# A change to a kernel

A Trainium2 kernel in raw Bass. Each change is traced through the code before it is run; then its result is given, and at the end why.

## The inputs

From the reference program:

~~~python
kernel_name = 'mk_adj_resnorm_d2_adj_r2_3f2e95'
~~~

The reference program's inputs, by name, type and shape:

~~~text
x: float32 [64, 128, 384]
adj: float32 [64, 128, 128]
L0_gnn_Wl: float32 [2, 384, 384]
L0_gnn_bl: float32 [2, 384]
L0_gnn_Ws: float32 [2, 384, 384]
L0_gnn_bs: float32 [2, 384]
L0_gnn_Wr: float32 [2, 384, 384]
L0_gnn_br: float32 [2, 384]
L0_gnn_ln_w: float32 [2, 384]
L0_gnn_ln_b: float32 [2, 384]
L1_gnn_wq: float32 [384, 384]
L1_gnn_bq: float32 [384]
L1_gnn_wk: float32 [384, 384]
L1_gnn_bk: float32 [384]
L1_gnn_wv: float32 [384, 384]
L1_gnn_bv: float32 [384]
L1_gnn_wo: float32 [384, 384]
L1_gnn_bo: float32 [384]
L1_gnn_w1: float32 [384, 1536]
L1_gnn_b1: float32 [1536]
L1_gnn_w2: float32 [1536, 384]
L1_gnn_b2: float32 [384]
L1_gnn_alpha1: float32 [384]
L1_gnn_gamma1: float32 [384]
L1_gnn_alpha2: float32 [384]
L1_gnn_gamma2: float32 [384]
~~~

## The kernel

This version passes the check below. Parts that the changes do not touch are left out, as marked.

~~~python
from contextlib import ExitStack
import concourse.bass as bass
from concourse import mybir
ALU = mybir.AluOpType
ACT = mybir.ActivationFunctionType
AX = mybir.AxisListType
F32 = mybir.dt.float32
F32R = mybir.dt.float32r
def phase_graph_conv(nc, ident, exponent, x_ring, x1_out, s_free, s_x1_in, x, adj, w_gcn, rows_gcn, x1, w_attn, w_split, n_batch, S, D, H):
    KC = D // 128
    N_LAYER = 2
    LN_EPS_GCN = 1e-12
# ... lines 13 to 15 left out
    RING = 4
    L, R, SELF = 0, 1, 2
    GAIN, SHIFT = 3, 4
    with ExitStack() as ctx:
        def sb(name, shape, dt=F32):
            return ctx.enter_context(nc.sbuf_tensor(name, shape, dt))
        def sem(name):
            return ctx.enter_context(nc.semaphore(name))
# ... lines 24 to 27 left out
        rows = [sb(f"a_rows{l}", [128, 5, D]) for l in range(N_LAYER)]
        x_in = x_ring
        adj_in = [sb(f"a_adj_in{s}", [128, S]) for s in range(RING)]
# ... lines 31 to 41 left out
        attn = sb("a_attn", [128, 2, S])
# ... lines 43 to 76 left out
        s_whi = sem("s_whi")
        s_wlo = [[sem(f"s_wlo{l}{m}") for m in range(3)] for l in range(N_LAYER)]
        s_in = [sem(f"s_in{s}") for s in range(RING)]
        s_t = sem("s_t")
# ... lines 81 to 112 left out
        s_o = sem("s_o")
        s_y = sem("s_y")
# ... lines 115 to 127 left out
        def wait(eng, s, value):
            if not isinstance(value, int) or value > 0:
                eng.wait_ge(s, value)
        def steps(eng, half):
            for t in range(RING):
                half(0, t, 0)
                if t > 0:
                    half(0, t, 1)
            with eng.Fori(0, n_batch // RING - 2) as i:
                for off in range(RING, 2 * RING):
                    half(i, off, 0)
                    half(i, off, 1)
            for t in range(n_batch - RING, n_batch):
                half(t // RING, t % RING, 0)
                half(t // RING, t % RING, 1)
            half(n_batch // RING, n_batch % RING, 1)
        def buffers_free(n):
            return 1 if isinstance(n, int) and n == 1 else n - 1
        def three_passes(eng, out, a, b, start, stop):
            a_hi, a_lo = a
            b_hi, b_lo = b
            eng.matmul(out, a_hi, b_hi, start=start, stop=False)
            eng.matmul(out, a_hi, b_lo, start=False, stop=False)
            return eng.matmul(out, a_lo, b_hi, start=False, stop=stop)
        def flat(ap):
            return ap.rearrange("p a b -> p (a b)")
# ... lines 154 to 175 left out
        with nc.Block() as block:
# ... lines 177 to 496 left out
            def _(pe):
# ... lines 498 to 511 left out
                def half(i, off, layer):
# ... lines 513 to 553 left out
                    for a in range(2):
                        mm = pe.transpose(p_aT[:, a * 128:(a + 1) * 128], attn[:, a, :], ident[:, :])
                    mm.then_inc(s_aT, 1)
# ... lines 557 to 560 left out
                    if first:
# ... lines 562 to 565 left out
                    pe.wait_ge(s_hr_lo, q + 1)
                    pe.wait_ge(s_aT_lo, q + 1)
                    wait(pe, s_ctx_s, q - 1)
                    three_passes(pe, p_ctx[par][:, 0:D], (aT_hi[:, 0, :], aT_lo[:, 0, :]), (hl_hi[:, :], hl_lo[:, :]),
                                 True, False)
# ... lines 571 to 577 stand in the diff
    NCH = H * HP // 128
    GB = 4
    NT = GB * S
    RMS_EPS = 1e-6
    SCALE = float(DH) ** -0.5
    XR = 4
    PERIOD = 2 * GB
    with ExitStack() as ctx:
        def sb(name, shape, dt=F32):
            return ctx.enter_context(nc.sbuf_tensor(name, shape, dt))
        def sem(name):
            return ctx.enter_context(nc.semaphore(name))
        (wq_hi, wq_lo), (wk_hi, wk_lo), (wv_hi, wv_lo), (wo_hi, wo_lo) = w_split
        w1_hi, w1_lo = w1_split
        b_qk = sb("b_b_qk", [128, 2, NCH])
        rows = sb("b_rows", [128, 4, D])
        w1_raw = [sb(f"b_w1_raw{s}", [128, NT]) for s in range(2)]
        x_in = x_ring
        x_res = [sb(f"b_x_res{s}", [128, D]) for s in range(2)]
        x_bo = [sb(f"b_x_bo{s}", [128, D]) for s in range(2)]
        adj_in = [sb(f"b_adj_in{p}", [128, GB, S]) for p in range(2)]
        xT_hi = [sb(f"b_xT_hi{p}", [128, KC, NT], F32R) for p in range(2)]
        xT_lo = [sb(f"b_xT_lo{p}", [128, KC, NT], F32R) for p in range(2)]
        q_sb, k_sb = ([sb(f"b_{a}{p}", [128, NT]) for p in range(2)] for a in "qk")
        v_sb = [sb(f"b_v{p}", [128, GB, D]) for p in range(2)]
        prob = [sb(f"b_prob{p}", [128, 2, GB, S]) for p in range(2)]
        neg_max = [sb(f"b_neg_max{p}", [128, 2 * GB]) for p in range(2)]
        row_sum = [sb(f"b_row_sum{p}", [128, 2, GB]) for p in range(2)]
        r_sum = [sb(f"b_r_sum{p}", [128, 2, GB]) for p in range(2)]
        pT_sb = sb("b_pT_sb", [128, 2 * GB, S])
        context = [sb(f"b_context{p}", [128, GB, D]) for p in range(2)]
        cT_hi = sb("b_cT_hi", [128, KC * 128], F32R)
        cT_lo = sb("b_cT_lo", [128, KC * 128], F32R)
        y = [sb(f"b_y{s}", [128, D]) for s in range(2)]
        square = sb("b_square", [128, D])
        sum_sq = [sb(f"b_sum_sq{s}", [128, 1]) for s in range(2)]
# ... lines 614 to 620 stand in the diff
        p_pT = ctx.enter_context(nc.psum_tensor("b_p_pT", [128, 2 * GB, S], F32))
        p_c = ctx.enter_context(nc.psum_tensor("b_p_c", [128, 512], F32))
        p_m = ctx.enter_context(nc.psum_tensor("b_p_m", [128, 512], F32))
        s_const = sem("b_s_const")
        s_small = sem("b_s_small")
        s_wload = [sem(f"b_s_wload{s}") for s in range(2)]
        s_whi, s_wlo = sem("b_s_whi"), sem("b_s_wlo")
        s_x = s_x1_in
        s_xr = [sem(f"b_s_xr{s}") for s in range(2)]
        s_adj = [sem(f"b_s_adj{p}") for p in range(2)]
        s_t, s_t_hi, s_t_lo = sem("b_s_t"), sem("b_s_t_hi"), sem("b_s_t_lo")
        s_q, s_q_sb = sem("b_s_q"), sem("b_s_q_sb")
        s_k, s_k_sb = sem("b_s_k"), sem("b_s_k_sb")
        s_v, s_v_sb = sem("b_s_v"), sem("b_s_v_sb")
        s_sc = sem("b_s_sc")
        s_logit = sem("b_s_logit")
        s_max = sem("b_s_max")
        s_exp = sem("b_s_exp")
        s_rsum = sem("b_s_rsum")
        s_pT, s_pT_sb = sem("b_s_pT"), sem("b_s_pT_sb")
        s_c = sem("b_s_c")
        s_cn = sem("b_s_cn")
        s_cT, s_cT_hi, s_cT_lo = sem("b_s_cT"), sem("b_s_cT_hi"), sem("b_s_cT_lo")
        s_o = sem("b_s_o")
# ... lines 645 to 651 stand in the diff
                self.static = isinstance(i, int)
                self.no = i * PERIOD + off
                self.exists = not self.static or 0 <= self.no < n_batch
                self.sub = off % GB
                self.par = (off // GB) % 2
                self.odd = off % 2
            def plus(self, d):
                return Item(self.i, self.off + d)
            def over(self, m):
                return self.i * (PERIOD // m) + self.off // m
        def wait(eng, s, value):
            if not isinstance(value, int) or value > 0:
                eng.wait_ge(s, value)
        def flat(ap):
            return ap.rearrange("p a b -> p (a b)")
        def t_bank(j):
            if j.static and j.no < 5:
# ... lines 669 to 681 stand in the diff
            b_hi, b_lo = b
            eng.matmul(out, a_hi, b_hi, start=start, stop=False)
            eng.matmul(out, a_hi, b_lo, start=False, stop=False)
            return eng.matmul(out, a_lo, b_hi, start=False, stop=stop)
        COLS = w1.shape[2] // NT
        N_PIECE = KC * COLS
        def w1_piece(j):
            k, c = divmod(j, COLS)
            c = slice(c * NT, (c + 1) * NT)
            return w1[k][:, c], w1_hi[:, k, c], w1_lo[:, k, c]
        def piece_at(n):
            j = n.no - (n_batch - PERIOD) if n.static else -1
            return j if 0 <= j < N_PIECE else None
# ... lines 695 to 707 stand in the diff
                    j = n.plus(7)
                    if j.exists and not (j.static and j.no < XR):
                        wait(sp, s_t, j.no - XR + 1)
                        sp.dma_start(x_in[j.off % XR][:, :], x1[j.no]).then_inc(s_x[j.off % XR], 16)
                    j = n.plus(5)
                    if j.exists and not (j.static and j.no < GB):
                        wait(sp, s_logit, j.no * 2 - 2 * (GB + j.sub))
                        sp.dma_start(adj_in[j.par][:, j.sub, :], adj[j.no]).then_inc(s_adj[j.par], 16)
                    j = n.plus(-4)
                    if j.exists:
                        wait(sp, s_xbo, j.no - 1)
                        sp.dma_start(x_res[j.odd][:, :], x1[j.no]).then_inc(s_xr[j.odd], 16)
                    j = n.plus(-7)
# ... lines 721 to 726 stand in the diff
                            wait(sp, s_wlo, j - 1)
# ... lines 728 to 736 stand in the diff
                pool.wait_ge(s_small, 16 * 5)
                def step(n):
                    j = n.plus(-5)
                    if j.exists:
                        pool.wait_ge(s_xr[j.odd], j.over(2) * 16 + 16)
                        wait(pool, s_y, j.no - 1)
                        pool.tensor_tensor(x_bo[j.odd][:, :], x_res[j.odd][:, :], rows[:, 0, :],
                                           ALU.add).then_inc(s_xbo, 1)
                    j = n.plus(-6)
                    if j.exists:
                        pool.wait_ge(s_ms, j.no + 1)
                        pool.tensor_tensor(r_rms[:, :], mean_sq[:, :], exponent[:, :], ALU.pow).then_inc(s_rms, 1)
# ... lines 749 to 755 stand in the diff
                    act.wait_ge(s_max, n.no * 2 + (h + 1))
                    if h == 0:
                        wait(act, s_rsum, n.no - 1)
                    for b in range(GB):
                        e = act.activation(prob[n.odd][:, h, b, :], prob[n.odd][:, h, b, :], ACT.Exp,
# ... lines 761 to 766 stand in the diff
                        act.wait_ge(s_t, j.no + 1)
                        act.activation(xT_hi[j.par][:, :, j.sub * S:(j.sub + 1) * S],
                                       t_bank(j)[:, 0:D].rearrange("p (k n) -> p k n", k=KC), ACT.Copy).then_inc(s_t_hi, 1)
                    j = n.plus(-1)
                    if j.exists:
                        act.wait_ge(s_pT, j.no + 1)
                        act.activation(flat(pT_sb[:, :, :]), flat(p_pT[:, :, :]), ACT.Copy).then_inc(s_pT_sb, 1)
# ... lines 774 to 776 left out
                    if j.exists:
                        act.wait_ge(s_cT, j.no + 1)
                        act.activation(cT_hi[:, :], p_m[:, 0:D], ACT.Copy).then_inc(s_cT_hi, 1)
                    j = n.plus(1)
                    if j.exists:
                        if j.static and j.no == 0:
                            act.wait_ge(s_small, 16 * 5)
                        act.wait_ge(s_q, j.no + 1)
                        act.activation(q_sb[j.odd][:, :], p_q[:, :], ACT.Identity,
                                       bias=b_qk[:, 0, j.sub:j.sub + 1]).then_inc(s_q_sb, 1)
                    if n.exists:
                        exps(n, 1).then_inc(s_exp, 1)
                    j = n.plus(1)
                    if j.exists:
                        act.wait_ge(s_k, j.no + 1)
                        act.activation(k_sb[j.odd][:, :], p_k[:, :], ACT.Identity,
# ... lines 793 to 809 stand in the diff
                        if j.static and j.no == 0:
                            dve.wait_ge(s_small, 16 * 5)
                        dve.wait_ge(s_v, j.no + 1)
                        dve.tensor_tensor(v_sb[j.par][:, j.sub, :], p_m[:, 0:D], rows[:, 3, :], ALU.add).then_inc(s_v_sb, 1)
                    if n.exists:
                        dve.wait_ge(s_adj[n.par], n.over(PERIOD) * (16 * GB) + 16 * GB)
                        wait(dve, s_pT, n.no - 1)
                        for h in range(2):
                            dve.wait_ge(s_sc, n.no * 2 + (h + 1))
                            dve.scalar_tensor_tensor(out=flat(prob[n.odd][:, h, :, :]), in0=flat(p_s[:, h, :, :]), scalar=SCALE,
                                                     in1=flat(adj_in[n.par][:, :, :]), op0=ALU.mult, op1=ALU.add)\
                               .then_inc(s_logit, 1)
                            dve.wait_ge(s_logit, n.no * 2 + (h + 1))
                            dve.tensor_reduce(neg_max[n.odd][:, h * GB:(h + 1) * GB], prob[n.odd][:, h, :, :], AX.X, ALU.max,
                                              negate=True).then_inc(s_max, 1)
                    j = n.plus(5)
                    if j.exists:
                        dve.wait_ge(s_t_hi, j.no + 1)
                        c = slice(j.sub * S, (j.sub + 1) * S)
                        dve.tensor_tensor(xT_lo[j.par][:, :, c], t_bank(j)[:, 0:D].rearrange("p (k n) -> p k n", k=KC),
                                          xT_hi[j.par][:, :, c].bitcast(F32), ALU.subtract).then_inc(s_t_lo, 1)
                    j = n.plus(-1)
                    if j.exists:
                        dve.wait_ge(s_exp, j.no + 1)
                        dve.reciprocal(flat(r_sum[j.odd][:, :, :]), flat(row_sum[j.odd][:, :, :])).then_inc(s_rsum, 1)
                    j = n.plus(-2)
                    if j.exists:
                        dve.wait_ge(s_c, j.no + 1)
                        wait(dve, s_rsum, j.no + 1)
                        for h in range(2):
                            head = 2 * j.sub + h
                            c = dve.tensor_tensor(context[j.par][:, :, head * DH:(head + 1) * DH],
                                                  p_c[:, h * GB * DH:(h + 1) * GB * DH].rearrange("p (b d) -> p b d", b=GB),
                                                  r_sum[j.odd][:, h, :].unsqueeze(2).broadcast_to([128, GB, DH]), ALU.mult)
                        c.then_inc(s_cn, 1)
                    j = n.plus(-5)
                    if j.exists:
                        dve.wait_ge(s_cT_hi, j.no + 1)
# ... lines 848 to 871 stand in the diff
                    c = slice(j.sub * 128, (j.sub + 1) * 128)
                    for k in range(KC):
                        mm = three_passes(pe, out[:, :], (hi[:, k, c], lo[:, k, c]),
                                          (xT_hi[j.par][:, k, :], xT_lo[j.par][:, k, :]), k == 0, k == KC - 1)
                    return mm
                def step(n):
                    if n.exists:
                        pe.wait_ge(s_q_sb, n.no + 1)
                        pe.wait_ge(s_k_sb, n.no + 1)
                        wait(pe, s_logit, n.no * 2)
                        for h in range(2):
                            r = slice(h * HP, h * HP + DH)
                            for b in range(GB):
                                c = slice(b * S, (b + 1) * S)
                                mm = pe.matmul(p_s[:, h, b, :], q_sb[n.odd][r, c], k_sb[n.odd][r, c], start=True, stop=True)
                            if h == 0:
                                mm.then_inc(s_sc, 1)
                        mm.then_inc(s_sc, 1)
                    j = n.plus(5)
                    if j.exists:
# ... lines 892 to 896 left out
                        for k in range(KC):
                            mm = pe.transpose(t_bank(j)[:, k * 128:(k + 1) * 128], x_in[j.off % XR][:, k * 128:(k + 1) * 128],
# ... lines 899 to 901 left out
                    if j.exists:
                        pe.wait_ge(s_exp, j.no + 1)
                        wait(pe, s_pT_sb, j.no)
                        for h in range(2):
                            for b in range(GB):
                                mm = pe.transpose(p_pT[:, h * GB + b, :], prob[j.odd][:, h, b, :], ident[:, :])
# ... lines 908 to 914 left out
                    if j.exists:
# ... lines 916 to 921 left out
                        for k in range(KC):
                            mm = pe.transpose(p_m[:, k * 128:(k + 1) * 128],
# ... lines 924 to 930 left out
                    if j.exists:
                        pe.wait_ge(s_cT_lo, j.no + 1)
                        for k in range(KC):
                            c = slice(k * 128, (k + 1) * 128)
                            mm = three_passes(pe, p_m[:, 0:D], (cT_hi[:, c], cT_lo[:, c]),
# ... lines 936 to 938 left out
                    if j.exists:
                        pe.wait_ge(s_pT_sb, j.no + 1)
                        pe.wait_ge(s_v_sb, j.no - j.sub + GB)
                        wait(pe, s_cn, j.no)
                        for h in range(2):
                            head = 2 * j.sub + h
                            d = slice(head * DH, (head + 1) * DH)
                            for b in range(GB):
                                i = h * GB + b
                                mm = pe.matmul(p_c[:, i * DH:(i + 1) * DH], pT_sb[:, i, :], v_sb[j.par][:, b, d],
                                               start=True, stop=True)
                        mm.then_inc(s_c, 1)
                    j = n.plus(3)
                    if j.exists:
                        pe.wait_ge(s_t_lo, j.no + 1)
                        if n.plus(-5).exists:
                            pe.wait_ge(s_y, n.plus(-5).no + 1)
                        elif n.plus(5).static and n.plus(5).no < 5:
                            wait(pe, s_v_sb, j.no)
                        elif n.plus(5).exists:
                            pe.wait_ge(s_t_lo, n.plus(5).no + 1)
                        for k in range(KC):
                            c = slice(j.sub * S, (j.sub + 1) * S)
                            mm = three_passes(pe, p_m[:, 0:D], (xT_hi[j.par][:, k, c], xT_lo[j.par][:, k, c]),
# ... lines 963 to 969 stand in the diff
    NG = n_batch // GB
    NT = GB * S
    RMS_EPS = 1e-6
    LN_EPS = 1e-5
    T_STEP = {2: 0, 4: 1, 6: 2, 8: 3}
    with ExitStack() as ctx:
        def sb(name, shape, dt=F32):
            return ctx.enter_context(nc.sbuf_tensor(name, shape, dt))
        def sem(name):
            return ctx.enter_context(nc.semaphore(name))
        w1_hi, w1_lo = w1_split
# ... lines 981 to 984 left out
        rows = sb("c_rows", [128, 3, D])
        x2_in = [sb(f"c_x2_in{p}", [128, GB, D]) for p in range(2)]
        x1_in = [sb(f"c_x1_in{p}", [128, GB, D]) for p in range(2)]
        xT_hi = [sb(f"c_xT_hi{p}", [128, KC, NT], F32R) for p in range(2)]
        xT_lo = [sb(f"c_xT_lo{p}", [128, KC, NT], F32R) for p in range(2)]
# ... lines 990 to 993 left out
        square = sb("c_square", [128, D])
        sum_sq = [sb(f"c_sum_sq{b}", [128, 1]) for b in range(GB)]
        mean_sq = [sb(f"c_mean_sq{b}", [128, 1]) for b in range(GB)]
        r_rms = [sb(f"c_r_rms{b}", [128, 1]) for b in range(GB)]
# ... lines 998 to 1004 left out
        def bank(name):
            return ctx.enter_context(nc.psum_tensor(name, [128, 512], F32))
# ... lines 1007 to 1009 left out
        s_small = sem("c_s_small")
        s_wload = [sem(f"c_s_wload{k}") for k in range(KC)]
        s_whi = sem("c_s_whi")
        s_wlo = sem("c_s_wlo")
        s_wlo_pool = sem("c_s_wlo_pool")
        s_x2 = [sem(f"c_s_x2_{p}") for p in range(2)]
        s_x1 = [sem(f"c_s_x1_{p}") for p in range(2)]
        s_t = sem("c_s_t")
# ... lines 1018 to 1027 left out
        s_y = sem("c_s_y")
        s_sq = sem("c_s_sq")
        s_ms = sem("c_s_ms")
        s_rms = sem("c_s_rms")
        s_z = sem("c_s_z")
# ... lines 1033 to 1037 left out
        s_o = sem("c_s_o")
        s_store = [sem(f"c_s_store{b}") for b in range(GB)]
        def wait(eng, s, value):
            if not isinstance(value, int) or value > 0:
                eng.wait_ge(s, value)
# ... lines 1043 to 1048 left out
        def is_last(i, p):
            return isinstance(i, int) and 2 * i + p == NG - 1
        def is_first(i, p):
            return isinstance(i, int) and 2 * i + p == 0
        def all_groups(eng, group):
            for p in range(2):
                group(0, p)
            with eng.Fori(1, NG // 2 - 1) as i:
# ... lines 1057 to 1060 left out
        x1_v = x1.rearrange("(g b) s d -> g s b d", b=GB)
        x2_v = x2.rearrange("(g b) s d -> g s b d", b=GB)
        W_PARTS = [tuple(half[:, k * (FC // KC):(k + 1) * (FC // KC), :].rearrange("p c n -> p (c n)")
                         for half in (w2_hi, w2_lo)) for k in range(KC)]
        def t_bank(b, first):
            return p_f2[b] if first else p_T
# ... lines 1067 to 1077 stand in the diff
                        wait(sp, s_y, batches(i, p, 0))
                        wait(sp, s_xb, batches(i, p, 0))
                        sp.dma_start(x2_in[1 - p][:, :, :], x2_v[groups(i, p) + 1]).then_inc(s_x2[1 - p], 16)
                        wait(sp, s_sum, batches(i, p, 0))
                        sp.dma_start(x1_in[1 - p][:, :, :], x1_v[groups(i, p) + 1]).then_inc(s_x1[1 - p], 16)
                    if not is_first(i, p):
                        for b in range(GB):
                            n = i * (2 * GB) + (p * GB + b - GB)
                            sp.wait_ge(s_o, n + 1)
                            sp.dma_start(out[n], o_out[b][:, :]).then_inc(s_store[b], 16)
                all_groups(sp, group)
                for b in range(GB):
                    n = n_batch - GB + b
                    sp.wait_ge(s_o, n + 1)
                    sp.dma_start(out[n], o_out[b][:, :]).then_inc(s_store[b], 16)
                for b in range(GB):
                    sp.wait_ge(s_store[b], 16 * NG)
            @block.gpsimd
            def _(pool):
                for k in range(1, KC):
                    hi, lo = W_PARTS[k]
                    pool.wait_ge(s_whi, k + 1)
# ... lines 1100 to 1118 left out
                def group(i, p):
                    if not is_first(i, p):
                        finals(i, p)
                    for b in range(GB):
                        pool.wait_ge(s_x2[p], i * 16 + 16)
                        pool.wait_ge(s_t, batches(i, p, b) + 1)
                        pool.tensor_tensor(x2_in[p][:, b, :], x2_in[p][:, b, :], rows[:, 0, :], ALU.add).then_inc(s_xb, 1)
                    for b in range(GB):
                        pool.wait_ge(s_x1[p], i * 16 + 16)
                        pool.tensor_tensor(x1_in[p][:, b, :], x1_in[p][:, b, :], rows[:, 2, :], ALU.add).then_inc(s_xg, 1)
# ... lines 1129 to 1131 left out
            def _(act):
                def transposed_hi(i, p, b, first=False):
                    act.wait_ge(s_t, batches(i, p, b) + 1)
                    act.activation(xT_hi[p % 2][:, :, b * S:(b + 1) * S],
                                   t_bank(b, first)[:, 0:D].rearrange("p (k n) -> p k n", k=KC),
# ... lines 1137 to 1143 stand in the diff
                weights_hi(0)
                def silu(n, par, f):
                    act.wait_ge(s_f1, n + 1)
                    wait(act, s_hid_lo, n)
                    act.activation(hid[:, :], p_f1[par][:, :], ACT.Silu, bias=b1_col[:, f:f + 1]).then_inc(s_silu, 1)
                def squares(i, p):
                    for b in range(GB):
                        n = batches(i, p, b)
                        act.wait_ge(s_y, n + 1)
                        wait(act, s_sq, n)
                        act.activation(square[:, :], y[b][:, :], ACT.Square,
# ... lines 1155 to 1160 stand in the diff
                    for f in range(FC):
                        if not (is_last(i, p) and f == FC - 1):
                            silu(chunks(i, p, f) + 1, (f + 1) % 2, (f + 1) % FC)
                        if f in T_STEP and not is_last(i, p):
                            transposed_hi(i, p + 1, T_STEP[f])
                        if f == 0 and not is_first(i, p):
                            squares(i, p - 1)
                all_groups(act, group)
                squares(NG // 2, -1)
            @block.vector
            def _(dve):
                def transposed_lo(i, p, b, first=False):
                    dve.wait_ge(s_t_hi, batches(i, p, b) + 1)
                    dve.tensor_tensor(xT_lo[p % 2][:, :, b * S:(b + 1) * S],
                                      t_bank(b, first)[:, 0:D].rearrange("p (k n) -> p k n", k=KC),
                                      xT_hi[p % 2][:, :, b * S:(b + 1) * S].bitcast(F32), ALU.subtract).then_inc(s_t_lo, 1)
                for b in range(GB):
                    transposed_lo(0, 0, b, True)
# ... lines 1179 to 1185 stand in the diff
                    dve.tensor_copy(hid_hi[par][:, :], hid[:, :]).then_inc(s_hid_hi, 1)
                    dve.wait_ge(s_hid_hi, n + 1)
                    dve.tensor_tensor(hid_lo[par][:, :], hid[:, :], hid_hi[par][:, :].bitcast(F32),
                                      ALU.subtract).then_inc(s_hid_lo, 1)
                def sums(i, p):
                    for b in range(GB):
# ... lines 1192 to 1195 left out
                        else:
                            dve.wait_ge(s_hid_used, chunks(i, p, FC))
                        dve.tensor_tensor(y[b][:, :], p_f2[b][:, 0:D], x2_in[p][:, b, :], ALU.add).then_inc(s_y, 1)
                def mean_square(n, b):
                    dve.wait_ge(s_sq, n + 1)
# ... lines 1201 to 1206 stand in the diff
                def statistics(n, b):
                    dve.wait_ge(s_sum, n + 1)
                    dve.bn_stats(stats[:, :], z[b][:, :]).then_inc(s_stats, 1)
                    dve.wait_ge(s_stats, n + 1)
# ... lines 1211 to 1213 left out
                    dve.tensor_scalar(var_eps[b][:, :], mv[b][:, 1:2], LN_EPS, None, ALU.add).then_inc(s_var, 1)
                def normalise(n, b, stores):
                    dve.wait_ge(s_rstd, n + 1)
                    wait(dve, s_store[b], stores)
                    dve.tensor_scalar(o_out[b][:, :], z[b][:, :], mv[b][:, 0:1], rstd[b][:, 0:1],
                                      ALU.subtract, ALU.mult).then_inc(s_o, 1)
                def finals(i, p, f):
                    for piece, lag in ((mean_square, 1), (scale_rms, 2), (statistics, 4)):
# ... lines 1222 to 1234 left out
                            finals(i, p, f)
                    sums(i, p)
                all_groups(dve, group)
                for f in range(FC):
                    finals(NG // 2, 0, f)
# ... lines 1240 to 1251 stand in the diff
                    c = slice(f * 128, (f + 1) * 128)
                    for k in range(KC):
                        pe.matmul(p_f1[par][:, :], w1_hi[:, k, c], xT_hi[p][:, k, :], start=(k == 0), stop=False)
                        pe.matmul(p_f1[par][:, :], w1_hi[:, k, c], xT_lo[p][:, k, :], start=False, stop=False)
                        mm = pe.matmul(p_f1[par][:, :], w1_lo[:, k, c], xT_hi[p][:, k, :], start=False, stop=(k == KC - 1))
                    mm.then_inc(s_f1, 1)
                def out_product(i, p, f):
                    n = chunks(i, p, f)
                    par = f % 2
                    pe.wait_ge(s_hid_lo, n + 1)
                    if is_first(i, p) and f % (FC // KC) == 0:
                        part = f // (FC // KC)
                        pe.wait_ge(s_wlo if part == 0 else s_wlo_pool, max(part, 1))
                    for b in range(GB):
                        if f == 0:
                            wait(pe, s_y, batches(i, p, b) - (GB - 1))
                        c = slice(b * S, (b + 1) * S)
                        pe.matmul(p_f2[b][:, 0:D], hid_hi[par][:, c], w2_hi[:, f, :], start=(f == 0), stop=False)
                        pe.matmul(p_f2[b][:, 0:D], hid_hi[par][:, c], w2_lo[:, f, :], start=False, stop=False)
                        mm = pe.matmul(p_f2[b][:, 0:D], hid_lo[par][:, c], w2_hi[:, f, :], start=False, stop=(f == FC - 1))
                        if b == GB - 1:
                            mm.then_inc(s_hid_used, 1)
# ... lines 1274 to 1291 left out
def make_constants(nc, ident, exponent):
    with nc.semaphore("k_s_const") as s_const, nc.Block() as block:
        @block.gpsimd
        def _(pool):
            pool.memset(ident[:, :], 0.0).then_inc(s_const, 1)
            pool.memset(exponent[:, :], -0.5)
            pool.wait_ge(s_const, 1)
            pool.affine_select(out=ident[:, :], in_=ident[:, :], compare_op=ALU.not_equal, fill=1.0,
                               base=0, pattern=[[-1, 128]], channel_multiplier=1)
def graph_stack_kernel(nc, x, adj, w_gcn, rows_gcn, w_attn, bqk, rows_at, w1, b1, w2, rows_ff, out):
    n_batch, S, D = x.shape
    F = b1.shape[0] * b1.shape[1]
    H = 2 * bqk.shape[3]
    KC = D // 128
    HP = 64
    x1 = nc.dram_tensor("x1_scratch", (n_batch, S, D), F32, kind="Internal").ap()
    x2 = nc.dram_tensor("x2_scratch", (n_batch, S, D), F32, kind="Internal").ap()
    with ExitStack() as ctx:
        def parts(name, cols, to):
            return [to.enter_context(nc.sbuf_tensor(f"{name}_{part}", [128, KC, cols], F32R)) for part in ("hi", "lo")]
        ident = ctx.enter_context(nc.sbuf_tensor("k_ident", [128, 128], F32))
        exponent = ctx.enter_context(nc.sbuf_tensor("k_exponent", [128, 1], F32))
# ... lines 1314 to 1330 stand in the diff
    P, D, F, H, L = 128, 384, 1536, 8, 2
    KC, FC = D // P, F // P
    a = {n: _np.asarray(v) for n, v in t.items()}
    def every_partition(*rows):
        stacked = _np.stack(rows)
        return _np.broadcast_to(stacked, (P, *stacked.shape))
    w = _np.stack([a['L0_gnn_Wl'], a['L0_gnn_Wr'], a['L0_gnn_Ws']], 1)
    w_gcn = w.transpose(0, 1, 3, 2).reshape(L, 3, KC, P, D).transpose(0, 1, 3, 2, 4).reshape(L, 3, P, KC * D)
    rows_gcn = _np.stack([a['L0_gnn_bl'], a['L0_gnn_br'], a['L0_gnn_bs'], a['L0_gnn_ln_w'], a['L0_gnn_ln_b']], 1)
    return {
        'x': a['x'],
        'adj': a['adj'],
        'w_gcn': w_gcn,
        'rows_gcn': _np.broadcast_to(rows_gcn[:, None], (L, P, 5, D)),
        'w_attn': _np.stack([a[f'L1_gnn_w{m}'] for m in 'qkvo']).reshape(4, KC, P, D).transpose(0, 2, 1, 3).reshape(4, P, KC * D),
        'bqk': _np.stack([a['L1_gnn_bq'], a['L1_gnn_bk']]).reshape(2, H // 2, 2, D // H).transpose(0, 2, 3, 1),
# ... lines 1347 to 1370 left out
~~~

## The check

Each version is built for the chip and then run in the instruction-level simulator with its race detector on. The run must end, and the outputs must be finite and agree with the reference within bounds. A version can fail by a data race, a semaphore race, a deadlock, NaN or inf, wrong values, a read of memory that it has not written, or a refusal by the build. The simulator fills memory that was never written with NaN and refuses most reads of bytes that still belong to an earlier tile. The race detector takes semaphore waits and drains, with what follows from them, as order. Queue order serves between TensorE's matmuls and transposes, except in the row-tile case below; on another engine it does not order a compute instruction's write after an earlier compute instruction's read, whatever the distance. It also counts as data races, when nothing orders them, two engines on one PSUM bank and 32-partition quadrant, reads included; two matmuls from different row tiles of one tiling mode into one bank and quadrant; and two Pool instructions in which different Q7 cores both read or both write the same 16 partitions, the cores being counted from each operand's start partition. A wait on an engine's compute instruction covers its earlier compute instructions. Most reads of SBUF or PSUM bytes last written under another tensor's name are refused, padding included.

## Change 1, to the kernel above

~~~diff
--- before.py
+++ after.py
@@ -571,7 +571,7 @@
                     three_passes(pe, p_ctx[par][:, 0:D], (aT_hi[:, 1, :], aT_lo[:, 1, :]), (hr_hi[:, :], hr_lo[:, :]),
                                  False, True).then_inc(s_ctx, 1)
                 steps(pe, half)
-def phase_attention(nc, ident, exponent, x_ring, s_x1_in, x1_stores, x1, adj, w_split, bqk, rows_at, x2, w1, w1_split, n_batch, S, D, H):
+def phase_attention(nc, ident, exponent, x_ring, x2_out, s_x1_in, x1_stores, s_x2_in, s_store, x1, adj, w_split, bqk, rows_at, x2, w1, w1_split, n_batch, S, D, H):
     KC = D // 128
     DH = D // H
     HP = 64
@@ -614,7 +614,6 @@
         mean_sq = sb("b_mean_sq", [128, 1])
         r_rms = sb("b_r_rms", [128, 1])
         z = sb("b_z", [128, D])
-        x2_out = [sb(f"b_x2_out{s}", [128, D]) for s in range(2)]
         p_q = ctx.enter_context(nc.psum_tensor("b_p_q", [128, NT], F32))
         p_k = ctx.enter_context(nc.psum_tensor("b_p_k", [128, NT], F32))
         p_s = ctx.enter_context(nc.psum_tensor("b_p_s", [128, 2, GB, S], F32))
@@ -645,7 +644,6 @@
         s_xbo = sem("b_s_xbo")
         s_y, s_sq, s_ms, s_rms = sem("b_s_y"), sem("b_s_sq"), sem("b_s_ms"), sem("b_s_rms")
         s_z, s_x2 = sem("b_s_z"), sem("b_s_x2")
-        s_store = [sem(f"b_s_store{s}") for s in range(2)]
         class Item:
             def __init__(self, i, off):
                 self.i, self.off = i, off
@@ -669,13 +667,18 @@
                 return (p_c, flat(p_pT[:, 0:GB, :]), flat(p_pT[:, GB:2 * GB, :]), flat(p_s[:, 0, :, :]), p_c)[j.no]
             return p_m
         LEAD, TAIL = 5, 7
-        def steps(eng, step):
+        last_group = [n_batch - GB + b for b in range(GB)]
+        cT_banks = (p_m, p_q, p_k, flat(p_s[:, 0, :, :]))
+        o_banks = (flat(p_s[:, 1, :, :]), flat(p_pT[:, 0:GB, :]), flat(p_pT[:, GB:2 * GB, :]), p_c)
+        cT_par = n_batch // GB % 2
+        last_cT = [(xT_hi[cT_par][:, :, b * S:(b + 1) * S], xT_lo[cT_par][:, :, b * S:(b + 1) * S]) for b in range(GB)]
+        def steps(eng, step, tail=1):
             for n in range(-LEAD, PERIOD):
                 step(Item(0, n))
             with eng.Fori(1, n_batch // PERIOD - 1) as i:
                 for off in range(PERIOD):
                     step(Item(i, off))
-            for n in range(n_batch - PERIOD, n_batch + TAIL):
+            for n in range(n_batch - PERIOD, n_batch + tail):
                 step(Item(0, n))
         def three_passes(eng, out, a, b, start, stop):
             a_hi, a_lo = a
@@ -695,13 +698,13 @@
         with nc.Block() as block:
             @block.sync
             def _(sp):
-                for b in range(GB):
-                    sp.dma_start(adj_in[0][:, b, :], adj[b]).then_inc(s_adj[0], 16)
+                sp.dma_start(rows[:, :, :], rows_at).then_inc(s_small, 16)
                 sp.wait_ge(s_const, 1)
                 for a in range(2):
                     for h in range(2):
                         sp.dma_start(b_qk[h * HP:h * HP + DH, a, :], bqk[a, h]).then_inc(s_small, 16)
-                sp.dma_start(rows[:, :, :], rows_at).then_inc(s_small, 16)
+                for b in range(GB):
+                    sp.dma_start(adj_in[0][:, b, :], adj[b]).then_inc(s_adj[0], 16)
                 for s, value in x1_stores:
                     sp.wait_ge(s, value)
                 def step(n):
@@ -721,6 +724,10 @@
                     if j.exists:
                         sp.wait_ge(s_x2, j.no + 1)
                         sp.dma_start(x2[j.no], x2_out[j.odd][:, :]).then_inc(s_store[j.odd], 16)
+                    if n.static and 0 <= n.no - n_batch < XR:
+                        sp.wait_ge(s_store[n.odd], 16)
+                        sp.wait_ge(s_t, n_batch)
+                        sp.dma_start(x_in[n.no % XR][:, :], x2[n.no % XR]).then_inc(s_x2_in, 16)
                     pieces = (0, 1) if piece_at(n) == 0 else (piece_at(n.plus(1)),)
                     for j in pieces:
                         if j is not None:
@@ -728,9 +735,7 @@
                             sp.dma_start(w1_raw[j % 2][:, :], w1_piece(j)[0]).then_inc(s_wload[j % 2], 16)
                 for m in range(-7, -LEAD):
                     step(Item(0, m))
-                steps(sp, step)
-                for s in range(2):
-                    sp.wait_ge(s_store[s], 16 * (n_batch // 2))
+                steps(sp, step, TAIL)
             @block.gpsimd
             def _(pool):
                 pool.memset(b_qk[:, :, :], 0.0).then_inc(s_const, 1)
@@ -749,7 +754,7 @@
                         pool.wait_ge(s_z, j.no + 1)
                         wait(pool, s_store[j.odd], j.over(2) * 16)
                         pool.tensor_tensor(x2_out[j.odd][:, :], z[:, :], rows[:, 2, :], ALU.add).then_inc(s_x2, 1)
-                steps(pool, step)
+                steps(pool, step, TAIL)
             @block.scalar
             def _(act):
                 def exps(n, h):
@@ -761,6 +766,11 @@
                                            bias=neg_max[n.odd][:, h * GB + b:h * GB + b + 1],
                                            accum_out=row_sum[n.odd][:, h, b:b + 1])
                     return e
+                def squares(j):
+                    act.wait_ge(s_y, j.no + 1)
+                    wait(act, s_sq, j.no)
+                    act.activation(square[:, :], y[j.odd][:, :], ACT.Square,
+                                   accum_out=sum_sq[j.odd][:, 0:1]).then_inc(s_sq, 1)
                 def step(n):
                     j = n.plus(5)
                     if j.exists:
@@ -793,17 +803,38 @@
                                        bias=b_qk[:, 1, j.sub:j.sub + 1]).then_inc(s_k_sb, 1)
                     j = n.plus(-5)
                     if j.exists:
-                        act.wait_ge(s_y, j.no + 1)
-                        wait(act, s_sq, j.no)
-                        act.activation(square[:, :], y[j.odd][:, :], ACT.Square,
-                                       accum_out=sum_sq[j.odd][:, 0:1]).then_inc(s_sq, 1)
+                        squares(j)
                     j = piece_at(n)
                     if j is not None:
                         act.wait_ge(s_wload[j % 2], 16 * (j // 2 + 1))
                         act.activation(w1_piece(j)[1], w1_raw[j % 2][:, :], ACT.Copy).then_inc(s_whi, 1)
                 steps(act, step)
+                for b, j in enumerate(last_group):
+                    act.wait_ge(s_cT, j + 1)
+                    act.activation(last_cT[b][0], cT_banks[b][:, 0:D].rearrange("p (k n) -> p k n", k=KC),
+                                   ACT.Copy).then_inc(s_cT_hi, 1)
+                for j in last_group:
+                    squares(Item(0, j))
             @block.vector
             def _(dve):
+                def mean_square(j):
+                    dve.wait_ge(s_sq, j.no + 1)
+                    dve.tensor_scalar(mean_sq[:, :], sum_sq[j.odd][:, :], 1.0 / D, RMS_EPS,
+                                      ALU.mult, ALU.add).then_inc(s_ms, 1)
+                def scale_rms(j):
+                    dve.wait_ge(s_rms, j.no + 1)
+                    wait(dve, s_x2, j.no)
+                    dve.scalar_tensor_tensor(out=z[:, :], in0=y[j.odd][:, :], scalar=r_rms[:, 0:1], in1=rows[:, 1, :],
+                                             op0=ALU.mult, op1=ALU.mult).then_inc(s_z, 1)
+                def residual_sum(j, product):
+                    dve.wait_ge(s_xbo, j.no + 1)
+                    wait(dve, s_z, j.no - 1)
+                    dve.wait_ge(s_o, j.no + 1)
+                    dve.tensor_tensor(y[j.odd][:, :], product[:, 0:D], x_bo[j.odd][:, :], ALU.add).then_inc(s_y, 1)
+                def w1_low(j):
+                    dve.wait_ge(s_whi, j + 1)
+                    _, hi, lo = w1_piece(j)
+                    dve.tensor_tensor(lo, w1_raw[j % 2][:, :], hi.bitcast(F32), ALU.subtract).then_inc(s_wlo, 1)
                 def step(n):
                     j = n.plus(2)
                     if j.exists:
@@ -848,24 +879,31 @@
                         dve.tensor_tensor(cT_lo[:, :], p_m[:, 0:D], cT_hi[:, :].bitcast(F32), ALU.subtract).then_inc(s_cT_lo, 1)
                     j = n.plus(-6)
                     if j.exists:
-                        dve.wait_ge(s_sq, j.no + 1)
-                        dve.tensor_scalar(mean_sq[:, :], sum_sq[j.odd][:, :], 1.0 / D, RMS_EPS,
-                                          ALU.mult, ALU.add).then_inc(s_ms, 1)
-                        dve.wait_ge(s_rms, j.no + 1)
-                        wait(dve, s_x2, j.no)
-                        dve.scalar_tensor_tensor(out=z[:, :], in0=y[j.odd][:, :], scalar=r_rms[:, 0:1], in1=rows[:, 1, :],
-                                                 op0=ALU.mult, op1=ALU.mult).then_inc(s_z, 1)
+                        mean_square(j)
+                        scale_rms(j)
                     j = n.plus(-5)
                     if j.exists:
-                        dve.wait_ge(s_xbo, j.no + 1)
-                        dve.wait_ge(s_o, j.no + 1)
-                        dve.tensor_tensor(y[j.odd][:, :], p_m[:, 0:D], x_bo[j.odd][:, :], ALU.add).then_inc(s_y, 1)
+                        residual_sum(j, p_m)
                     j = piece_at(n.plus(-1))
                     if j is not None:
-                        dve.wait_ge(s_whi, j + 1)
-                        _, hi, lo = w1_piece(j)
-                        dve.tensor_tensor(lo, w1_raw[j % 2][:, :], hi.bitcast(F32), ALU.subtract).then_inc(s_wlo, 1)
+                        w1_low(j)
                 steps(dve, step)
+                before = Item(0, n_batch - GB - 1)
+                mean_square(before)
+                for b, j in enumerate(last_group):
+                    dve.wait_ge(s_cT_hi, j + 1)
+                    hi, lo = last_cT[b]
+                    dve.tensor_tensor(lo, cT_banks[b][:, 0:D].rearrange("p (k n) -> p k n", k=KC), hi.bitcast(F32),
+                                      ALU.subtract).then_inc(s_cT_lo, 1)
+                scale_rms(before)
+                for b, j in enumerate(last_group):
+                    residual_sum(Item(0, j), o_banks[b])
+                    if b > 0:
+                        mean_square(Item(0, j - 1))
+                        scale_rms(Item(0, j - 1))
+                mean_square(Item(0, n_batch - 1))
+                scale_rms(Item(0, n_batch - 1))
+                w1_low(N_PIECE - 1)
             @block.tensor
             def _(pe):
                 def project(j, out, hi, lo):
@@ -963,7 +1001,23 @@
                                               (wv_hi[:, k, :], wv_lo[:, k, :]), k == 0, k == KC - 1)
                         mm.then_inc(s_v, 1)
                 steps(pe, step)
-def phase_feed_forward(nc, ident, exponent, x1, x2, w1_split, b1, w2, rows_ff, out, n_batch, S, D, F):
+                pe.wait_ge(s_cn, n_batch)
+                for b, j in enumerate(last_group):
+                    read, value = ((s_y, n_batch - GB), (s_q_sb, n_batch), (s_k_sb, n_batch), (s_logit, 2 * n_batch))[b]
+                    pe.wait_ge(read, value)
+                    for k in range(KC):
+                        mm = pe.transpose(cT_banks[b][:, k * 128:(k + 1) * 128],
+                                          context[Item(0, j).par][:, b, k * 128:(k + 1) * 128], ident[:, :])
+                    mm.then_inc(s_cT, 1)
+                pe.wait_ge(s_pT_sb, n_batch)
+                for b, j in enumerate(last_group):
+                    pe.wait_ge(s_cT_lo, j + 1)
+                    hi, lo = last_cT[b]
+                    for k in range(KC):
+                        mm = three_passes(pe, o_banks[b][:, 0:D], (hi[:, k, :], lo[:, k, :]),
+                                          (wo_hi[:, k, :], wo_lo[:, k, :]), k == 0, k == KC - 1)
+                    mm.then_inc(s_o, 1)
+def phase_feed_forward(nc, ident, exponent, x_ring, s_x2_in, x2_stores, x1, x2, w1_split, b1, w2, rows_ff, out, n_batch, S, D, F):
     KC = D // 128
     FC = F // 128
     GB = 4
@@ -1067,11 +1121,13 @@
         with nc.Block() as block:
             @block.sync
             def _(sp):
-                sp.dma_start(x2_in[0][:, :, :], x2_v[0]).then_inc(s_x2[0], 16)
                 sp.dma_start(b1_col[:, :], b1).then_inc(s_small, 16)
-                sp.dma_start(rows[:, :, :], rows_ff).then_inc(s_small, 16)
                 for k in range(KC):
                     sp.dma_start(w_raw[k][:, :], w2[k]).then_inc(s_wload[k], 16)
+                sp.dma_start(rows[:, :, :], rows_ff).then_inc(s_small, 16)
+                for s, value in x2_stores:
+                    sp.wait_ge(s, value)
+                sp.dma_start(x2_in[0][:, :, :], x2_v[0]).then_inc(s_x2[0], 16)
                 sp.dma_start(x1_in[0][:, :, :], x1_v[0]).then_inc(s_x1[0], 16)
                 def group(i, p):
                     if not is_last(i, p):
@@ -1137,7 +1193,6 @@
                                    ACT.Copy).then_inc(s_t_hi, 1)
                 for b in range(GB):
                     transposed_hi(0, 0, b, True)
-                act.wait_ge(s_small, 32)
                 def weights_hi(k):
                     act.wait_ge(s_wload[k], 16)
                     act.activation(W_PARTS[k][0], w_raw[k][:, :], ACT.Copy).then_inc(s_whi, 1)
@@ -1155,6 +1210,7 @@
                                        accum_out=sum_sq[b][:, 0:1]).then_inc(s_sq, 1)
                 def group(i, p):
                     if is_first(i, p):
+                        act.wait_ge(s_small, 32)
                         silu(0, 0, 0)
                         weights_hi(1)
                         weights_hi(2)
@@ -1179,7 +1235,6 @@
                 hi, lo = W_PARTS[0]
                 dve.wait_ge(s_whi, 1)
                 dve.tensor_tensor(lo, w_raw[0][:, :], hi.bitcast(F32), ALU.subtract).then_inc(s_wlo, 1)
-                dve.wait_ge(s_small, 32)
                 def hidden(n, par):
                     dve.wait_ge(s_silu, n + 1)
                     wait(dve, s_hid_used, n - 1)
@@ -1201,6 +1256,8 @@
                     dve.tensor_scalar(mean_sq[b][:, :], sum_sq[b][:, :], 1.0 / D, RMS_EPS,
                                       ALU.mult, ALU.add).then_inc(s_ms, 1)
                 def scale_rms(n, b):
+                    if isinstance(n, int) and n == 0:
+                        dve.wait_ge(s_small, 32)
                     dve.wait_ge(s_rms, n + 1)
                     dve.scalar_tensor_tensor(out=z[b][:, :], in0=y[b][:, :], scalar=r_rms[b][:, 0:1],
                                              in1=rows[:, 1, :], op0=ALU.mult, op1=ALU.mult).then_inc(s_z, 1)
@@ -1240,12 +1297,15 @@
             @block.tensor
             def _(pe):
                 def transposes(i, p, b, first=False):
-                    pe.wait_ge(s_x2[p % 2], i * 16 + 16 * (p // 2 + 1))
-                    if not first:
+                    if first:
+                        pe.wait_ge(s_x2_in, 16 * GB)
+                    else:
+                        pe.wait_ge(s_x2[p % 2], i * 16 + 16 * (p // 2 + 1))
                         wait(pe, s_t_lo, batches(i, p, b))
+                    src = x_ring[b][:, :] if first else x2_in[p % 2][:, b, :]
                     for k in range(KC):
                         mm = pe.transpose(t_bank(b, first)[:, k * 128:(k + 1) * 128],
-                                          x2_in[p % 2][:, b, k * 128:(k + 1) * 128], ident[:, :])
+                                          src[:, k * 128:(k + 1) * 128], ident[:, :])
                     mm.then_inc(s_t, 1)
                 def hidden_product(n, p, par, f):
                     wait(pe, s_silu, n - 1)
@@ -1314,17 +1374,22 @@
         w1_split = parts("k_w1", F, ctx)
         make_constants(nc, ident, exponent)
         RING = 4
+        x_ring = [ctx.enter_context(nc.sbuf_tensor(f"k_x_ring{s}", [128, D], F32)) for s in range(RING)]
+        x_out = [ctx.enter_context(nc.sbuf_tensor(f"k_x_out{s}", [128, D], F32)) for s in range(2)]
+        s_x1_in = [ctx.enter_context(nc.semaphore(f"s_x1_in{s}")) for s in range(RING)]
+        s_x2_in = ctx.enter_context(nc.semaphore("s_x2_in"))
+        s_x1_free = [ctx.enter_context(nc.semaphore(f"s_x1_free{s}")) for s in range(2)]
+        s_x2_store = [ctx.enter_context(nc.semaphore(f"s_x2_store{s}")) for s in range(2)]
+        x1_stores = [(s, 16 * (n_batch // 2 + 1)) for s in s_x1_free]
+        x2_stores = [(s, 16 * (n_batch // 2)) for s in s_x2_store]
         with ExitStack() as attn:
             w_split = [parts(f"k_w{m}", cols, attn) for m, cols in (("q", H * HP), ("k", H * HP), ("v", D), ("o", D))]
-            x_ring = [attn.enter_context(nc.sbuf_tensor(f"k_x_ring{s}", [128, D], F32)) for s in range(RING)]
-            x1_out = [attn.enter_context(nc.sbuf_tensor(f"k_x1_out{s}", [128, D], F32)) for s in range(2)]
-            s_x1_in = [attn.enter_context(nc.semaphore(f"s_x1_in{s}")) for s in range(RING)]
-            s_free = [attn.enter_context(nc.semaphore(f"s_x1_free{s}")) for s in range(2)]
-            phase_graph_conv(nc, ident, exponent, x_ring, x1_out, s_free, s_x1_in, x, adj, w_gcn, rows_gcn, x1,
+            phase_graph_conv(nc, ident, exponent, x_ring, x_out, s_x1_free, s_x1_in, x, adj, w_gcn, rows_gcn, x1,
                              w_attn, w_split, n_batch, S, D, H)
-            x1_stores = [(s, 16 * (n_batch // 2 + 1)) for s in s_free]
-            phase_attention(nc, ident, exponent, x_ring, s_x1_in, x1_stores, x1, adj, w_split, bqk, rows_at, x2, w1, w1_split, n_batch, S, D, H)
-        phase_feed_forward(nc, ident, exponent, x1, x2, w1_split, b1, w2, rows_ff, out, n_batch, S, D, F)
+            phase_attention(nc, ident, exponent, x_ring, x_out, s_x1_in, x1_stores, s_x2_in, s_x2_store, x1, adj,
+                            w_split, bqk, rows_at, x2, w1, w1_split, n_batch, S, D, H)
+        phase_feed_forward(nc, ident, exponent, x_ring, s_x2_in, x2_stores, x1, x2, w1_split, b1, w2, rows_ff, out,
+                           n_batch, S, D, F)
 _OUTS = [((64, 128, 384), 'float32')]
 def _laid_out(t):
     import numpy as _np
~~~

### Trace

1. Hunks in order.
 - `phase_attention` takes `x2_out`, `s_x2_in` and `s_store` from outside, and its own two `b_x2_out` buffers and `b_s_store` semaphores go.
 - `steps` gains `tail=1`. `last_group`, `cT_banks`, `o_banks` and `last_cT` are new.
 - SP reorders its first loads, reloads `x_in` from `x2` with `s_x2_in`, keeps `TAIL`, and drops the final store waits.
 - Pool keeps `TAIL`.
 - ACT, DVE and PE take the default tail and get hand-written endings over `s_cT`, `s_cT_hi`, `s_cT_lo`, `s_o`, `s_y`, `s_sq`, `s_ms`, `s_z` and `s_cn`.
 - Feed-forward reads the first group from `x_ring`, waits `x2_stores`, and moves the `s_small` waits.
 - The top level moves ring, out buffers and semaphores to the outer stack.

2. Numbers: n_batch = 64, S = 128, D = 384, H = 8, so DH = 48, KC = 3, GB = 4, NT = 512, PERIOD = 8. `last_group` = [60, 61, 62, 63]. `cT_par` = 16 % 2 = 0. Item 60 has par (60 // 4) % 2 = 15 % 2 = 1, so `last_cT` uses the other half of `xT_hi`/`xT_lo`, last filled for group 14 (items 56 to 59). Those readers are projections and value products of group 14, long before the end. `[128, KC, 128]` matches the three-chunk bank view.

3. Loop trips. The first part runs n = -5..7, the `Fori(1, 7)` part gives 8..55, and the closing part is `range(n_batch - PERIOD, n_batch + tail)`. With tail = 7 it is 56..70, so SP's `n.plus(-7)` reaches 63. With tail = 1 it is 56..64, so the last trip of ACT, DVE and PE is n = 64.

4. Does each stage that lags get all its items? At n = 64 an offset of -1 reaches 63, -2 reaches 62, -5 reaches 59, -6 reaches 58. The endings resume accordingly: `before = Item(0, n_batch - GB - 1)` is 59 and gets `mean_square` and `scale_rms`; squares, `cT_hi`, `cT_lo` and residual sums resume at 60. ACT's `piece_at(n)` at n = 64 gives piece 8 of N_PIECE = 9, and DVE's `piece_at(n.plus(-1))` gives 7, with `w1_low(N_PIECE - 1)` adding 8. Those counts agree and confirm that 64 is the last trip.

5. The offset of -2 is left. DVE has `j = n.plus(-2)`, then `dve.wait_ge(s_c, j.no + 1)`, two `tensor_tensor` into `context`, and `c.then_inc(s_cn, 1)`. Trips: n = 2 gives j = 0 and s_cn = 1; n = 32 gives j = 30 and s_cn = 31; n = 64 gives j = 62 and s_cn = 63. Item 63 would need n = 65, which DVE no longer runs. Is it done by hand in the ending? The DVE ending holds `mean_square`, the `last_cT` subtract loop, `scale_rms`, `residual_sum` and `w1_low`; none writes `context` or increments `s_cn`. The reciprocal of item 63 does happen, at `n.plus(-1)`, but the product that uses it does not.

6. PE after its steps: `pe.wait_ge(s_cn, n_batch)`, value 64. The printed increment of `s_cn` is only the one above, one per item. The whole DVE step from the logits to the context product is printed. The omitted ACT lines 774 to 776 and PE lines cannot be read, but the step that normalises `p_c` into `context` is DVE's, and PE's own `wait(pe, s_cn, j.no)` asks j for item j, which fits one increment per item. So the value stops at 63 and PE stays there.

7. Follow the stall. PE has not issued the new transposes, so `s_cT` stays at 60. ACT stops at `act.wait_ge(s_cT, 61)`. DVE passes `mean_square(before)` when squares of 59 are in, then stops at `dve.wait_ge(s_cT_hi, 61)`, ahead of `scale_rms(before)`. Pool can make `r_rms` for 59 but then stops at `pool.wait_ge(s_z, 60)`. SP, at n = 66, waits `s_x2` for 60 and stops. Nothing is left that could raise `s_cn`.

8. Could something fail before that point? The SP reload at n = 64 waits `s_store[0]` at 16 and `s_t` at 64, then overwrites `x_in[0]`. The transposes of all 64 items have completed by `s_t` = 64, and `x2[0]` was stored under `s_store[0]`. Two stores never share that semaphore in flight: Pool's `wait(pool, s_store[j.odd], j.over(2) * 16)` precedes the next write and so the next store. At n = 65 the same holds for `s_store[1]`. The DMA page's warning on shared semaphores is met for `s_x2_in` by a full-sum wait, 16 * GB = 64.

9. Reordered loads: `s_small` still gets five times 16, with readers waiting 80, and `s_adj[0]` gets four times 16. The memset wait `s_const` still precedes the `b_qk` loads. `x2_out` now carries the graph phase's stores; SP waits `x1_stores` before it proceeds, and Pool's first write to it follows `s_z`, which depends on loads SP issued later. That orders the reuse.

10. The added `wait(dve, s_z, j.no - 1)` in `residual_sum` asks for DVE's own earlier `scale_rms`: at n = 64, j = 59, s_z at 58 is met by items 0..57. No early stall there. SP's w1 pieces wait `s_wlo` at j - 1; piece 8 needs 7, supplied by DVE at n = 64 or before. The bank choices of the ending are never reached.

11. Weighing. The first 64 trips show no unordered access in the printed lines. The certain fault on every schedule is the count of `s_cn`: 63 increments against a wait for 64, since item 63's context product lies at n = 65. The forecast is a hang of PE, with ACT, DVE, Pool and SP behind it.

Verdict before the run: it deadlocks (chance of passing: 4 in 100).

### Result

The version deadlocked.

~~~text
DeadlockException: Deadlock detected!
simulate(): machine quiescent with 13 timeline(s) still parked — deadlock:
  The program has branches, so an instruction said to be still to come may never run.
  Core 0: PE is stuck at I-8175 (EventSemaphore, just before kernel.py:1009): b_s_cn (Sem203) is 63 and must be >= 64. Everything found on this core that adds to it has run; DVE I-6064 (TensorTensor, kernel.py:872) is the last in program order.
  Core 0: ACT is stuck at I-5255 (Activation, kernel.py:814): b_s_cT (Sem204) is 60 and must be >= 61. PE I-8178 (Matmult, kernel.py:1009) would add 1, but comes 3 instructions after I-8175, where PE is stuck; 3 more instructions would add to it.
  Core 0: SP is stuck at I-
~~~

## Trying a fix

Steps 5 and 6 found this: PE I-8175 needs `b_s_cn` 64 and has 63, with no adder left. DVE must supply item 63's context product after `steps`; placed inside trip 64 it would block `cT_lo`. The message is cut at SP.

~~~diff
--- before.py
+++ after.py
@@ -832,4 +832,13 @@
                     dve.wait_ge(s_o, j.no + 1)
                     dve.tensor_tensor(y[j.odd][:, :], product[:, 0:D], x_bo[j.odd][:, :], ALU.add).then_inc(s_y, 1)
+                def context_product(j):
+                    dve.wait_ge(s_c, j.no + 1)
+                    wait(dve, s_rsum, j.no + 1)
+                    for h in range(2):
+                        head = 2 * j.sub + h
+                        c = dve.tensor_tensor(context[j.par][:, :, head * DH:(head + 1) * DH],
+                                              p_c[:, h * GB * DH:(h + 1) * GB * DH].rearrange("p (b d) -> p b d", b=GB),
+                                              r_sum[j.odd][:, h, :].unsqueeze(2).broadcast_to([128, GB, DH]), ALU.mult)
+                    c.then_inc(s_cn, 1)
                 def w1_low(j):
                     dve.wait_ge(s_whi, j + 1)
@@ -866,12 +875,5 @@
                     j = n.plus(-2)
                     if j.exists:
-                        dve.wait_ge(s_c, j.no + 1)
-                        wait(dve, s_rsum, j.no + 1)
-                        for h in range(2):
-                            head = 2 * j.sub + h
-                            c = dve.tensor_tensor(context[j.par][:, :, head * DH:(head + 1) * DH],
-                                                  p_c[:, h * GB * DH:(h + 1) * GB * DH].rearrange("p (b d) -> p b d", b=GB),
-                                                  r_sum[j.odd][:, h, :].unsqueeze(2).broadcast_to([128, GB, DH]), ALU.mult)
-                        c.then_inc(s_cn, 1)
+                        context_product(j)
                     j = n.plus(-5)
                     if j.exists:
@@ -889,4 +891,5 @@
                         w1_low(j)
                 steps(dve, step)
+                context_product(Item(0, n_batch - 1))
                 before = Item(0, n_batch - GB - 1)
                 mean_square(before)
~~~

The helper keeps the waits on `s_c` and `s_rsum` and the one increment, so item 63 raises `s_cn` to 64. PE's value product for 63 likely runs in trip 64, because it must precede DVE's product by a trip. No space is added. The main risk is a second fault in the ending or in feed-forward, which never ran; the printed bank waits and the Pool, DVE and ACT counts of items 60 to 63 close. Chance of passing: 86 in 100.

The patched version passed the check.

The run confirms that the missing item was the one fault the check finds; the patched version was not run on a chip. The patch cures it: item 63's context is computed, and nothing of the change is given up. That a product "placed inside trip 64" would block `cT_lo` holds only for a place ahead of that subtraction, and it rests on left-out PE offsets; by the same reading the end of that trip would also serve (not run).

## Why change 1 failed

The old `range(n_batch - PERIOD, n_batch + TAIL)` protected these lines, as it reached n = 65 and thus the last item of the -2 offset.

The rule, from the code and the message: the increments that can still run must bring the semaphore up to the value that the wait asks for. The hang page of the Trainium skill names unsatisfiable waits as a cause of hangs, so a chip would hang too (not run).

The trace in hindsight. Steps 5 and 6 decided it, and both hold: one asked which trip handles the last item, the other set the increments against the wait. The message settles step 6's doubt about left-out lines, since everything found that adds to `b_s_cn` had run. It also confirms step 7's `s_cT` at 60 and ACT's place. The stops given for DVE and Pool are not in the printed part of the message, and SP's is cut off, so they rest on the code. Step 10 left the ending's bank choices untraced; the patched version runs them clean in the simulator.

To carry over. When a pipelined loop's shared tail is shortened and its last trips are written out by hand, compute for every stage offset the last item it reaches, and check that the ending resumes each one at the next item, against the final semaphore waits.
